# A change to a kernel

A Trainium2 kernel in raw Bass. Each change is traced through the code before it is run; then its result is given, and at the end why.

## The inputs

From the reference program:

~~~python
kernel_name = 'mk_gnn_ffn_d1_gnn_r8_1b2186'
_drawn_inputs = setup_inputs
def setup_inputs(seed: int=0):
    np.random.seed(seed)
    _w = jnp.asarray
    def _rec_inputs():
        import jax
        import jax.numpy as jnp
        _gk = jax.random.key(seed)
        x = -0.0002117 + 1 * jax.random.normal(jax.random.fold_in(_gk, 1), (6250, 256), jnp.float32)
        src = jax.random.randint(jax.random.fold_in(_gk, 2), (100000,), 0, 6250, jnp.int32)
        dst = jax.random.randint(jax.random.fold_in(_gk, 3), (100000,), 0, 6250, jnp.int32)
        _o = jnp.argsort(dst, stable=True)
        src = src[_o]
        dst = dst[_o]
        return (x, src, dst)
    x, src, dst = _rec_inputs()
    def _L0_gnn_setup():
        import jax, jax.numpy as jnp
        import numpy as np
        NEG = -1000.0
        SLOPE = 0.01
        N_NODES, N_EDGES, D_IN, D_OUT, N_HEADS = (12500, 200000, 256, 64, 4)
        key = jax.random.key(seed)
        k0, k1, k2, k3, k4 = jax.random.split(key, 5)
        h = jax.random.normal(k0, (N_NODES, D_IN), jnp.float32)
        src = jax.random.randint(k1, (N_EDGES,), 0, N_NODES)
        dst = jax.random.randint(k2, (N_EDGES,), 0, N_NODES)
        W = jax.random.normal(k3, (N_HEADS, D_IN, D_OUT), jnp.float32) / np.sqrt(D_IN)
        att = jax.random.normal(k4, (N_HEADS, 2 * D_OUT), jnp.float32) / np.sqrt(2.0 * D_OUT)
        return {'h': h, 'W': W, 'att': att, 'src': src, 'dst': dst}
    _L0_gnn_all = _L0_gnn_setup()
    _L0_gnn_in = {k: v for k, v in _L0_gnn_all.items() if k in ('W', 'att')}
    del _L0_gnn_all
    def _L0_ffn_setup():
        import jax, jax.numpy as jnp
        import numpy as np
        E = 8
        K = 2
        D = 256
        H = 512
        DOUT = 256
        EPS = 1e-05
        key = jax.random.key(seed)
        ks = jax.random.split(key, 9)
        s = 0.02
        return {'x': jax.random.normal(ks[0], (4, 1024, D), jnp.float32), 'gamma': 1.0 + 0.05 * jax.random.normal(ks[1], (D,), jnp.float32), 'beta': 0.05 * jax.random.normal(ks[2], (D,), jnp.float32), 'Wr': 0.01 * jax.random.normal(ks[3], (D, E), jnp.float32), 'br': jnp.zeros((E,), jnp.float32), 'W1': s * jax.random.normal(ks[4], (E, D, H), jnp.float32), 'b1': s * jax.random.normal(ks[5], (E, H), jnp.float32), 'W2': s * jax.random.normal(ks[6], (E, H, DOUT), jnp.float32), 'b2': s * jax.random.normal(ks[7], (E, DOUT), jnp.float32)}
    _L0_ffn_all = _L0_ffn_setup()
    _L0_ffn_in = {k: v for k, v in _L0_ffn_all.items() if k in ('gamma', 'beta', 'Wr', 'br', 'W1', 'b1', 'W2', 'b2')}
    del _L0_ffn_all
    return {'x': x, 'src': src, 'dst': dst, 'L0_gnn_W': _L0_gnn_in['W'], 'L0_gnn_att': _L0_gnn_in['att'], 'L0_ffn_gamma': _L0_ffn_in['gamma'], 'L0_ffn_beta': _L0_ffn_in['beta'], 'L0_ffn_Wr': _L0_ffn_in['Wr'], 'L0_ffn_br': _L0_ffn_in['br'], 'L0_ffn_W1': _L0_ffn_in['W1'], 'L0_ffn_b1': _L0_ffn_in['b1'], 'L0_ffn_W2': _L0_ffn_in['W2'], 'L0_ffn_b2': _L0_ffn_in['b2']}
def setup_inputs(seed=0):
    import zlib
    import numpy as np
    out = dict(_drawn_inputs(seed))
    spreads = {'L0_ffn_br': (0.0, 0.1)}
    factors = {'L0_ffn_gamma': 6.339, 'L0_ffn_beta': 5.221, 'L0_ffn_b1': 8.0, 'L0_ffn_b2': 4.402}
    for name, (base, spread) in spreads.items():
        noise = np.random.default_rng([zlib.crc32(name.encode()), seed]).standard_normal(out[name].shape)
        drawn = base * np.exp(spread * noise) if base else spread * noise
        out[name] = jnp.asarray(drawn.astype(out[name].dtype))
    for name, factor in factors.items():
        out[name] = (out[name] * factor).astype(out[name].dtype)
    return out
~~~

## The kernel

This version passes the check below. Parts that the changes do not touch are left out, as marked.

~~~python
from contextlib import ExitStack
import concourse.bass as bass
from concourse import mybir
P = 128
F32 = mybir.dt.float32
I32 = mybir.dt.int32
ALU = mybir.AluOpType
ACT = mybir.ActivationFunctionType
AX_X = mybir.AxisListType.X
DVE_ONLY = (mybir.EngineType.DVE,)
PE_ONLY = (mybir.EngineType.PE,)
WHY_IN_RANGE = "the table is clamped on the chip to the buffer's range"
N_NODES, N_EDGES = 6250, 100000
D = 256
HEADS, HD = 4, 64
HB = HD + 1
ROW = HEADS * HB + HEADS
E, TOPK, HID = 8, 2, 512
NT = -(-N_NODES // P) + 1
NP = NT * P
PAD_ROW = (NT - 1) * P
ET = -(-N_EDGES // P)
PAD_DST = 8191
SB = 32
NB = -(-(ET + NT - 2) // SB)
NB += NB % 2
STEPS = NB * SB
SJ = -(-(STEPS + 1) // P)
SP = SJ * P
ST_ = (TOPK * N_NODES + E * (P - 1)) // P
XB = 4
# ... lines 32 to 34 left out
BIG = 1e30
EPS = 1e-5
SLOPE, NEG = 0.01, -1000.0
class Chain:
    def __init__(self, eng, sem, base=0):
        self.eng, self.sem, self.base, self.n = eng, sem, base, 0
    def __call__(self, ins):
        self.n += 1
        ins.then_inc(self.sem, 1)
        self.eng.wait_ge(self.sem, self.base + self.n)
# ... lines 45 to 47 left out
    def sb(self, name, shape, dt=F32):
        return self.ctx.enter_context(self.nc.sbuf_tensor(name, shape, dt))
    def ps(self, name, shape):
        return self.ctx.enter_context(self.nc.psum_tensor(name, shape, F32))
    def sem(self, name):
        return self.ctx.enter_context(self.nc.semaphore(name))
# ... lines 54 to 72 left out
def step_table_phase(nc, K, dram, src, dst):
    CH = ET // 2
    with ExitStack() as ctx:
        m = Mem(nc, ctx)
        ends = m.sb("tile_ends", [1, 2, ET], I32)
# ... lines 78 to 87 left out
        idx = m.sb("step_rows_idx", [P, 3, SJ], I32)
        rows = m.sb("step_dst", [P, 3, SJ, P], I32)
# ... lines 90 to 96 left out
        dch, e_done, tbl_out = m.sem("dve_tbl"), m.sem("e_done"), m.sem("tbl_out")
# ... lines 98 to 131 left out
        def _(pool):
# ... lines 133 to 139 left out
            for j in range(SJ):
# ... lines 141 to 144 left out
                for out, table in ((rows[:, 1, j, :], dst), (srow[:, j, :], src)):
                    nc.gpsimd.indirect_dma_start(
                        out=out, out_offset=None, in_=table,
                        in_offset=bass.IndirectOffsetOnAxis(ap=e_int[:, j:j + 1], axis=0)).then_inc(rows_in, 16)
        @block.tensor
        def _(pe):
            pe.wait_ge(row_done, 1)
            for a in range(2):
                for c in range(2):
                    mm = nc.tensor.matmul(pb[:, 2 * a + c, 0:CH], K["ones"][0:1, :], row[0:1, a, c * CH:(c + 1) * CH],
# ... lines 155 to 161 left out
                nc.tensor.transpose(pt[:, n % 2, 0:P], source[:, n // 2, :], K["ident"][:]).then_inc(turned, 1)
        @block.vector
        def _(dve):
# ... lines 165 to 206 left out
def chain_table_phase(nc, K):
    with ExitStack() as ctx:
        m = Mem(nc, ctx)
        first = m.sb("first_loc", [1, NB])
        pf = m.ps("first_ps", [P, 512])
        dch, first_done, f_bc = m.sem("dve_ch"), m.sem("first_done"), m.sem("first_bcast")
        block = ctx.enter_context(nc.Block())
        @block.tensor
        def _(pe):
            pe.wait_ge(first_done, 1)
            nc.tensor.matmul(pf[:, 0:NB], K["ones"][0:1, :], first[:], start=True, stop=True).then_inc(f_bc, 1)
        @block.vector
        def _(dve):
            v = nc.vector
            link = Chain(dve, dch)
            v.tensor_copy(first[:], K["loc_dst"][0:1, 0:STEPS].rearrange("a (b k) -> a b k", k=SB)[:, :, 0]
                          ).then_inc(first_done, 1)
            for o, name in enumerate(("reset_fwd", "reset_bwd")):
                link(v.tensor_reduce(K["whole"][:, o, :], K[name][:], AX_X, ALU.min))
            link(v.tensor_scalar(K["goes_on"][:], K["reset_fwd"][0:1, :, 0], 0.0, None, ALU.is_equal))
            dve.wait_ge(f_bc, 1)
            link(v.tensor_scalar(K["first_node"][:], pf[:, 0:NB], K["iota_col"][:, 0:1], None, ALU.is_equal))
def mean_and_rstd(nc, dve, link, stats, mean, rstd, tmp, var_ready, std_ready, n):
# ... lines 230 to 239 left out
    v.tensor_scalar(rstd, tmp, 1.0 / D, None, ALU.mult).then_inc(var_ready, 1)
    dve.wait_ge(std_ready, n)
    link(v.reciprocal(rstd, rstd))
def node_phase(nc, K, dram, x, W, att):
    ZC = HEADS * HD
    CHUNKS = 5
    TC = NT // CHUNKS
    with ExitStack() as ctx:
# ... lines 248 to 258 left out
        dch, zch, att_bc, w_ready = m.sem("dve_n"), m.sem("dve_z"), m.sem("att_bc"), m.sem("w_ready")
# ... lines 260 to 264 left out
        def _(sp):
# ... lines 266 to 281 left out
        def _(pe):
            pe.sem_inc(xn_free, 2)
            pe.wait_ge(w_s, 16 * (HEADS + 1))
            pe.wait_ge(K["setup"], 1)
            nc.tensor.matmul(a_ps[:], K["ones"][0:1, :], att_in[:], start=True, stop=True).then_inc(att_bc, 1)
            pe.wait_ge(w_ready, 1)
            with pe.Fori(0, NT // 2) as i:
                for u in range(2):
                    pe.wait_ge(xn_done, i * 2 + (u + 1))
                    for k in range(2):
                        mm = nc.tensor.transpose(t_ps[:, u, k * P:(k + 1) * P], xn[:, u, k * P:(k + 1) * P],
                                                 K["ident"][:])
                    mm.then_inc(xt_done, 1)
                    pe.wait_ge(xt_copied, i * 2 + (u + 1))
                    pe.wait_ge(z_free, i * 2 + (u + 1))
                    for k in range(2):
                        mm = nc.tensor.matmul(z_ps[:, u, 0:ZC + 2 * HEADS], xT[:, u, k, :], w_all[:, k, :],
                                              start=(k == 0), stop=(k == 1))
                    mm.then_inc(z_done, 1)
        @block.scalar
        def _(act):
# ... lines 303 to 310 left out
        def _(dve):
            v = nc.vector
            link = Chain(dve, dch)
            dve.sem_inc(z_free, 2)
            link(v.memset(zrow[:], 1.0))
            link(v.memset(K["acc"][:], 0.0))
            dve.sem_inc(K["setup"], 1)
# ... lines 318 to 325 left out
            dve.sem_inc(w_ready, 1)
            for c in range(CHUNKS):
                dve.wait_ge(x_in[c], 16)
                with dve.Fori(c * TC, (c + 1) * TC) as t:
                    v.bn_stats(stats[:, bass.ds(t, 1), :].rearrange("p a c -> p (a c)"),
                               xr[:, bass.ds(t, 1), :].rearrange("p a c -> p (a c)")).then_inc(stats_done, 1)
            dve.wait_ge(stats_done, NT)
            mean_and_rstd(nc, dve, link, stats[:], mean[:], rstd[:], tmp[:], var_ready, std_ready, 1)
            def normalise(t, u, count):
                dve.wait_ge(xt_done, count) if count is not None else None
                v.tensor_scalar(xn[:, u], xr[:, bass.ds(t, 1), :].rearrange("p a c -> p (a c)"),
                                mean[:, bass.ds(t, 1)], rstd[:, bass.ds(t, 1)],
                                ALU.subtract, ALU.mult).then_inc(xn_done, 1)
# ... lines 339 to 342 left out
            def take_rows(t, u, i):
# ... lines 344 to 346 left out
                v.tensor_copy(zrow[:, u, 0:HEADS * HB].rearrange("p (h f) -> p h f", h=HEADS)[:, :, 0:HD],
                              z_ps[:, u, 0:ZC].rearrange("p (h f) -> p h f", h=HEADS)).then_inc(zch, 1)
                v.tensor_copy(zrow[:, u, HEADS * HB:], z_ps[:, u, ZC:ZC + HEADS]).then_inc(zch, 1)
                v.tensor_copy(K["ed"][:, bass.ds(t, 1), :].rearrange("p a h -> p (a h)"),
                              z_ps[:, u, ZC + HEADS:ZC + 2 * HEADS]).then_inc(z_free, 1)
                dve.wait_ge(zch, t * 2 + 2)
                dve.sem_inc(z_copied, 1)
# ... lines 354 to 356 left out
            with dve.Fori(1, NT // 2 - 1) as i:
# ... lines 358 to 363 left out
def lasting(nc, ctx):
    m = Mem(nc, ctx)
    return {
        "ident": m.sb("ident", [P, P]), "iota_row": m.sb("iota_row", [P, P]), "iota_col": m.sb("iota_col", [P, 1]),
        "ones": m.sb("ones", [P, P]), "eps": m.sb("eps", [P, 1]), "setup": m.sem("setup"),
        "acc": m.sb("acc", [P, NT, HEADS * HB]),
    }
def graph_tables(nc, ctx):
    m = Mem(nc, ctx)
    return {
        "step_node": m.sb("step_node", [1, STEPS + SB], I32),
        "loc_dst": m.sb("loc_dst", [P, SP]),
        "src_idx": m.sb("src_idx", [P, SP], I32),
        "reset_fwd": m.sb("reset_fwd", [P, NB, P]),
        "reset_bwd": m.sb("reset_bwd", [P, NB, P]),
        "whole": m.sb("whole", [P, 2, NB]),
        "goes_on": m.sb("goes_on", [1, NB]), "first_node": m.sb("first_node", [P, NB]),
        "ed": m.sb("ed", [P, NT, HEADS]),
    }
def expert_buffers(nc, ctx):
    m = Mem(nc, ctx)
    return {
        "w1": m.sb("w1_all", [P, 2, E * HID]), "w2": m.sb("w2_all", [P, 4, E * D]),
        "b1": m.sb("b1_all", [P, E * HID]), "b2": m.sb("b2_all", [P, E * D]), "weights_in": m.sem("weights_in"),
        "tile_expert": m.sb("tile_expert", [1, STX], I32), "slot_w": m.sb("slot_w", [STX, P]),
        "xn_now": m.sb("xn_now", [P, 2, D]),
    }
def edge_phase(nc, K, dram):
# ... lines 392 to 398 stand in the diff
        onehot = m.sb("onehot", [P, 2, SB, P])
# ... lines 400 to 406 stand in the diff
        init = m.sb("chain_init", [P, 2])
        mx4, dl4, g4 = m.sb("mx4", [1, HEADS]), m.sb("dl4", [1, HEADS]), m.sb("g4", [1, HEADS])
# ... lines 409 to 415 stand in the diff
        issuing = m.sem("edge_gathers_issuing")
        oh_built, oh_free, oht_ps, oht_sb, oht_free = (m.sem("oh_built"), m.sem("oh_free"), m.sem("oht_ps"),
                                                       m.sem("oht_sb"), m.sem("oht_free"))
        ed_done, dch = m.sem("ed_done"), m.sem("dve_edge")
        sc_ready, sc_turned, ends_ready, ends_turned = (m.sem("sc_ready"), m.sem("sc_turned"), m.sem("ends_ready"),
                                                        m.sem("ends_turned"))
        chain_ready, init_done, dl_ready, g_done, enter_ready = (m.sem("chain_ready"), m.sem("init_done"), m.sem("dl_ready"),
# ... lines 423 to 453 stand in the diff
                    mm = nc.tensor.transpose(t_ps[:, g % 2, q * P:(q + 1) * P], onehot[:, u, g * 4 + q, :], ident)
                mm.then_inc(oht_ps, 1)
            def dst_scores(b, g, node):
                pe.wait_ge(oht_sb, b * G4 + (g + 1))
                for q in range(4):
                    k = g * 4 + q
                    mm = nc.tensor.matmul(ed_ps[:, k * HEADS:(k + 1) * HEADS], onehot_t[:, g % 2, q, :],
                                          K["ed"][:, bass.ds(node[k % 8], 1), :].rearrange("p a h -> p (a h)"),
                                          start=True, stop=True)
                mm.then_inc(ed_done, 1)
            def nodes_of(b, g):
# ... lines 465 to 470 stand in the diff
                turn_group(0, 0, g)
# ... lines 472 to 638 stand in the diff
    NR = NT * E
    KT = TOPK * NT
    acc, table = K["acc"], dram["slot_table"]
    with ExitStack() as ctx:
        m = Mem(nc, ctx)
        xin = m.sb("x_chunk", [P, 2, TC, D])
        stats, mean, rstd, tmp = (m.sb("stats2", [P, NT, 6]), m.sb("mean2", [P, NT]), m.sb("rstd2", [P, NT]),
                                  m.sb("ln_tmp2", [P, NT]))
        den, den2 = m.sb("den", [P, NT, HEADS]), m.sb("den2", [P, NT, HEADS])
        att = m.sb("att_out", [P, 2, D])
        gam, bet, br_b = m.sb("gamma_b", [P, D]), m.sb("beta_b", [P, D]), m.sb("br_b", [P, E])
        wr = m.sb("wr", [P, 2, E])
        xT = m.sb("xT2", [P, 2, 2, P])
        lg, lg2 = m.sb("logits", [P, NT, E]), m.sb("logits2", [P, NT, E])
        iota_e, valid = m.sb("iota_expert", [P, E]), m.sb("valid", [P, NT])
        tok_f, tok_i = m.sb("token_f", [P, NT]), m.sb("token_i", [P, NT], I32)
        best, which = m.sb("best", [P, TOPK, NT]), m.sb("which", [P, TOPK, NT])
# ... lines 656 to 660 left out
        pos, pos_i = m.sb("pos", [P, TOPK, NT]), m.sb("pos_i", [P, NT, TOPK], I32)
        wgt, pay = m.sb("wgt", [P, TOPK, NT]), m.sb("payload", [P, NT, TOPK, 2], I32)
        pay_now, pos_now = m.sb("pay_now", [P, 2, TOPK, 2], I32), m.sb("pos_now", [P, 2, TOPK], I32)
        before = m.sb("before", [P, P])
        blank = m.sb("blank_slots", [STX, P, 2], I32)
# ... lines 666 to 670 left out
        dch, x1_done, x1_out, made = m.sem("dve_t"), m.sem("x1_done"), m.sem("x1_out"), m.sem("made")
# ... lines 672 to 676 left out
        issuing = m.sem("slot_scatters_issuing")
        now_c, scat, gb, norm_c = m.sem("now_c"), m.sems("scattered", 2), m.sem("gb"), m.sem("norm_c")
        block = ctx.enter_context(nc.Block())
        def tile(t):
            return acc[:, bass.ds(t, 1), 0:D].rearrange("p a f -> p (a f)")
        @block.sync
        def _(sp):
# ... lines 684 to 686 left out
            for o, a in ((gam, gamma), (bet, beta), (br_b, br)):
                sp.dma_start(o[:], a.rearrange("(o d) -> o d", o=1).broadcast_to([P, a.shape[0]])
# ... lines 689 to 697 left out
            for c in range(CHUNKS):
                sp.wait_ge(x_used, (c + 1) * TC)
                sp.dma_start(out[c * TC * P:(c + 1) * TC * P, :].rearrange("(t p) d -> p t d", p=P),
                             acc[:, c * TC:(c + 1) * TC, 0:D]).then_inc(x1_out, 16)
            with sp.Fori(0, NT // 2) as i:
                for u in range(2):
                    sp.wait_ge(norm_c, i * 2 + (u + 1))
                    sp.dma_start(dram["xn"][bass.ds((i * 2 + u) * P, P), :], M["xn_now"][:, u]).then_inc(xn_out[u], 16)
# ... lines 706 to 710 left out
        def _(pool):
# ... lines 712 to 716 left out
            pool.sem_inc(made, 1)
# ... lines 718 to 726 left out
            pool.sem_inc(made, 1)
            pool.wait_ge(pay_done, 1)
            pool.wait_ge(blank_out, 16)
            def scatter_pair(i):
                for u in range(2):
                    if not isinstance(i, int):
                        pool.wait_ge(scat[u], i * (16 * TOPK))
                    g.tensor_copy(pay_now[:, u].rearrange("p k c -> p (k c)"),
                                  pay[:, bass.ds(i * 2 + u, 1)].rearrange("p a k c -> p (a k c)")).then_inc(now_c, 1)
# ... lines 736 to 738 left out
                    pool.sem_inc(issuing, 1)
                    for k in range(TOPK):
                        g.indirect_dma_start(out=table, in_=pay_now[:, u, k, :], in_offset=None,
                                             out_offset=bass.IndirectOffsetOnAxis(ap=pos_now[:, u, k:k + 1], axis=0)
# ... lines 743 to 749 left out
        def _(pe):
            pe.wait_ge(small_in, 64)
            with pe.Fori(0, NT // 2) as i:
                for u in range(2):
                    pe.wait_ge(norm_c, i * 2 + (u + 1))
                    for k in range(2):
                        mm = nc.tensor.transpose(t_ps[:, u, k * P:(k + 1) * P], M["xn_now"][:, u, k * P:(k + 1) * P],
                                                 K["ident"][:])
                    mm.then_inc(xt_done, 1)
                    pe.wait_ge(xt_cp, i * 2 + (u + 1))
                    pe.wait_ge(l_free, i * 2 + (u + 1))
                    for k in range(2):
                        mm = nc.tensor.matmul(l_ps[:, u, 0:E], xT[:, u, k, :], wr[:, k, :], start=(k == 0),
                                              stop=(k == 1))
                    mm.then_inc(l_done, 1)
            pe.wait_ge(oh_done, 1)
            pe.wait_ge(made, 2)
            for k in range(TOPK):
                rhs = oh[:, k].rearrange("p t e -> p (t e)")
                nc.tensor.matmul(r_ps[:, k, 0:NR], before[:], rhs, start=True, stop=True)
                mm = nc.tensor.matmul(r_ps[:, 2 + k, 0:NR], K["ones"][:], rhs, start=True, stop=True)
            mm.then_inc(r_done, 1)
        @block.scalar
        def _(act):
# ... lines 774 to 792 left out
            nc.scalar.activation(wgt[:, 1, :], wgt[:, 1, :], ACT.Exp).then_inc(ex_out, 1)
            act.wait_ge(w_in, 16 * 8)
        @block.vector
        def _(dve):
            v = nc.vector
            link = Chain(dve, dch)
            dve.sem_inc(l_free, 2)
# ... lines 800 to 803 left out
            for c in range(CHUNKS):
                dve.wait_ge(x_in[c % 2], 16 * (c // 2 + 1))
                with dve.Fori(0, TC) as i:
                    t = i + c * TC
                    a = acc[:, bass.ds(t, 1), :].rearrange("p a (h f) -> p (a h) f", h=HEADS)
                    v.tensor_tensor(att[:, 0].rearrange("p (h f) -> p h f", h=HEADS), a[:, :, 0:HD],
                                    den[:, bass.ds(t, 1), :].rearrange("p a h -> p (a h)").unsqueeze(2)
                                    .broadcast_to([P, HEADS, HD]), ALU.mult).then_inc(ach, 1)
                    dve.wait_ge(ach, t + 1)
                    v.tensor_tensor(tile(t), att[:, 0], xin[:, c % 2, bass.ds(i, 1), :].rearrange("p a d -> p (a d)"),
                                    ALU.add).then_inc(x_used, 1)
# ... lines 815 to 881 left out
            link(v.tensor_tensor_scan(ctl[:], K["ones"][:, 0:E], ntl[:], 0.0, ALU.mult, ALU.add))
# ... lines 883 to 919 left out
        raw_in, dch, rawf_done, s_t, ready = (m.sem("raw_in"), m.sem("dve_x"), m.sem("rawf"), m.sem("s_t"),
                                              m.sem("slots_ready"))
        ic, gath, scat = m.sem("idx_c"), m.sems("xg_in", XB), m.sem("y_added")
# ... lines 923 to 926 left out
        y_free, issuing = m.sem("y_free"), m.sem("indirect_issuing")
# ... lines 928 to 1064 left out
def build(nc, x, src, dst, W, att, gamma, beta, Wr, br, W1, b1, W2, b2, out):
    def scratch(name, shape, dt):
        return nc.dram_tensor(name, shape, dt, kind="Internal").ap()
    dram = {
        "z_table": scratch("z_table", (NP, ROW), F32), "xn": scratch("xn_rows", (NP, D), F32),
        "step_edge_tile": scratch("step_edge_tile", (SP + 2,), I32),
        "step_node_tile": scratch("step_node_tile", (SP,), I32), "flags": scratch("step_flags", (2, SP, P), F32),
        "slot_table": scratch("slot_table", ((STX + 2 * TOPK) * P, 2), I32),
    }
    with ExitStack() as ctx:
        K = lasting(nc, ctx)
# ... lines 1076 to 1082 left out
        M = expert_buffers(nc, ctx)
# ... lines 1084 to 1109 left out
~~~

## The check

Each version is built for the chip and then run in the instruction-level simulator with its race detector on. The run must end, and the outputs must be finite and agree with the reference within bounds. A version can fail by a data race, a semaphore race, a deadlock, NaN or inf, wrong values, a read of memory that it has not written, or a refusal by the build. The simulator fills memory that was never written with NaN and refuses most reads of bytes that still belong to an earlier tile.

## Change 1, to the kernel above

~~~diff
--- before.py
+++ after.py
@@ -392,7 +392,9 @@
     G4 = SB // 4
     S8 = SB // 8
     HK = HEADS * (SB + 1)
-    Y = 4
+    YG = 4
+    Y = 2 * YG
+    GROUPS = SB // YG
     with ExitStack() as ctx:
         m = Mem(nc, ctx)
         rows = m.sb("edge_rows", [P, 2, SB, ROW])
@@ -400,7 +402,8 @@
         onehot_t = m.sb("onehot_t", [P, 2, 4, P])
         idx = m.sb("edge_idx", [P, 2, SB], I32)
         sc, sc2 = m.sb("scores", [P, HEADS, SB]), m.sb("scores2", [P, HEADS, SB])
-        fwd, bwd, top = m.sb("fwd", [P, P]), m.sb("bwd", [P, P]), m.sb("top", [P, P])
+        fwd, bwd = m.sb("fwd", [P, P]), m.sb("bwd", [P, P])
+        top = sc2[:].rearrange("p h k -> p (h k)")
         ends = m.sb("chain_in", [1, 2, 2, HK])
         chain = m.sb("chain_max", [1, 2, HK])
         enter = m.sb("chain_enter", [1, 2, P])
@@ -409,7 +412,7 @@
         node_scale = m.sb("node_scale", [P, HEADS])
         whole_now = m.sb("whole_now", [P, 2])
         wt = m.sb("weights", [P, 2, HEADS, SB])
-        y = m.sb("weighted", [P, Y, HEADS * HB])
+        y = m.sb("weighted", [P, 2, YG, HEADS * HB])
         t_ps, ed_ps, e_ps = m.ps("oh_ps", [P, 2, 512]), m.ps("ed_ps", [P, 512]), m.ps("e_ps", [P, 512])
         small, out_ps = m.ps("small_ps", [P, 512]), m.ps("out_ps", [P, 2, 512])
         gath, rows_free, idx_c = m.sems("gathered", 2), m.sem("rows_free"), m.sem("idx_copied")
@@ -423,31 +426,39 @@
                                                     m.sem("g_done"), m.sem("enter_ready"))
         gm_ready, gm_bc, x_ready, x_turned, w_done = (m.sem("gm_ready"), m.sem("gm_bc"), m.sem("x_ready"),
                                                       m.sem("x_turned"), m.sem("w_done"))
-        y_ready, mm_done, acc_done = m.sem("y_ready"), m.sem("mm_done"), m.sem("acc_done")
+        y_ready, mm_done = m.sem("y_ready"), m.sem("mm_done")
         sums_ok = m.sem("sums_ok")
+        prev_node = m.sb("last_node_before", [1, NB], I32)
+        dmain, prepared = m.sem("dve_steps"), m.sem("edge_prepared")
+        stage_over = m.sem("stage_over")
+        BUILD = {0: (0, 1), 1: (2, 3)}
+        SCORES, MAXIMA, CHAINS, ENTER, SCALE = 3, 4, 5, 6, 7
+        TURN = {0: "T0 T1", 1: "D0 T2 D1 T3 D2 T4", 2: "D3 T5 D4 T6 D5 T7", 3: "D6 D7"}
+        T_SCORES, T_ENDS, T_ENTER, T_WEIGHTS = 3, 4, 5, 6
         block = ctx.enter_context(nc.Block())
         def heads(ap):
             return ap.rearrange("a (h k) -> a h k", h=HEADS)
         @block.gpsimd
         def _(pool):
-            pool.sem_inc(rows_free, 2)
+            Q = SB // 4
+            pool.sem_inc(rows_free, 7)
             with pool.Fori(0, NB // 2) as i:
                 for u in range(2):
-                    pool.wait_ge(rows_free, i * 2 + (u + 1))
-                    nc.gpsimd.tensor_copy(idx[:, u], K["src_idx"][:, bass.ds(i * (2 * SB) + u * SB, SB)]
-                                          ).then_inc(idx_c, 1)
-                    pool.wait_ge(idx_c, i * 2 + (u + 1))
-                    pool.sem_inc(issuing, 1)
-                    for k in range(SB):
-                        nc.gpsimd.indirect_dma_start(
-                            out=rows[:, u, k, :], out_offset=None, in_=dram["z_table"],
-                            in_offset=bass.IndirectOffsetOnAxis(ap=idx[:, u, k:k + 1], axis=0)
-                        ).then_inc(gath[u], 16)
+                    for q in range(4):
+                        pool.wait_ge(rows_free, i * 8 + (4 * u + q + 1))
+                        if q == 0:
+                            nc.gpsimd.tensor_copy(idx[:, u], K["src_idx"][:, bass.ds(i * (2 * SB) + u * SB, SB)]
+                                                  ).then_inc(idx_c, 1)
+                            pool.wait_ge(idx_c, i * 2 + (u + 1))
+                        pool.sem_inc(issuing, 1)
+                        for k in range(q * Q, (q + 1) * Q):
+                            nc.gpsimd.indirect_dma_start(
+                                out=rows[:, u, k, :], out_offset=None, in_=dram["z_table"],
+                                in_offset=bass.IndirectOffsetOnAxis(ap=idx[:, u, k:k + 1], axis=0)
+                            ).then_inc(gath[u], 16)
         @block.tensor
         def _(pe):
             ident = K["ident"][:]
-            pe.sem_inc(oht_free, 2)
-            pe.sem_inc(oh_free, 2)
             def turn_group(b, u, g):
                 pe.wait_ge(oh_built, b * S8 + (g // 2 + 1))
                 for q in range(4):
@@ -465,6 +476,55 @@
                 return nc.values_load_multi_w_load_instructions(
                     K["step_node"][0:1, bass.ds(b * SB + g * 4, 8)], engines=PE_ONLY, min_val=0,
                     max_val=NT - 1, skip_runtime_bounds_check_because=WHY_IN_RANGE)[1]
+            def turn_scores(b):
+                pe.wait_ge(sc_ready, b + 1)
+                nc.tensor.transpose(e_ps[:, 0:P], sc[:].rearrange("p h k -> p (h k)"), ident).then_inc(sc_turned, 1)
+            def turn_ends(b):
+                pe.wait_ge(ends_ready, b * 2 + 2)
+                for o, col in enumerate((fwd[:, P - 1:P], bwd[:, 0:1])):
+                    nc.tensor.transpose(small[0:1, 2 * o * P:(2 * o + 1) * P], col, ident)
+                    mm = nc.tensor.transpose(small[0:1, (2 * o + 1) * P:(2 * o + 2) * P], whole_now[:, o:o + 1],
+                                             ident)
+                mm.then_inc(ends_turned, 1)
+            def turn_entering(b):
+                pe.wait_ge(enter_ready, b * 2 + 2)
+                for o in range(2):
+                    mm = nc.tensor.matmul(small[:, o:o + 1], enter[0:1, o], K["ones"][0:1, 0:1], start=True,
+                                          stop=True)
+                mm.then_inc(init_done, 1)
+            def turn_weights(b):
+                pe.wait_ge(gm_ready, b + 1)
+                nc.tensor.matmul(small[:, 0:HEADS], K["ones"][0:1, :], g4[:], start=True, stop=True
+                                 ).then_inc(gm_bc, 1)
+                pe.wait_ge(x_ready, b + 1)
+                nc.tensor.transpose(e_ps[:, 0:P], top, ident).then_inc(x_turned, 1)
+            def steps(b, u, ahead):
+                node = None
+                for g in range(GROUPS):
+                    pe.wait_ge(y_ready, b * GROUPS + (g + 1))
+                    for k in range(g * YG, (g + 1) * YG):
+                        if k:
+                            pe.wait_ge(sums_ok, b * SB + (k + 1))
+                        nc.tensor.matmul(out_ps[:, u, 0:HEADS * HB], onehot[:, u, k, :], y[:, g % 2, k % YG],
+                                         start=(k == 0), stop=True, skip_group_check=True).then_inc(mm_done, 1)
+                    if not ahead:
+                        continue
+                    for op in TURN.get(g, "").split():
+                        n = int(op[1:])
+                        if op[0] == "T":
+                            turn_group(b + 1, 1 - u, n)
+                        else:
+                            if n % 2 == 0:
+                                node = nodes_of(b + 1, n)
+                            dst_scores(b + 1, n, node)
+                    if g == T_SCORES:
+                        turn_scores(b + 1)
+                    if g == T_ENDS:
+                        turn_ends(b + 1)
+                    if g == T_ENTER:
+                        turn_entering(b + 1)
+                    if g == T_WEIGHTS:
+                        turn_weights(b + 1)
             pe.sem_inc(mm_done, Y)
             node = None
             for g in range(G4):
@@ -472,167 +532,194 @@
                 if g % 2 == 0:
                     node = nodes_of(0, g)
                 dst_scores(0, g, node)
-            with pe.Fori(0, NB // 2) as i:
-                for u in range(2):
-                    b = i * 2 + u
-                    pe.wait_ge(sc_ready, b + 1)
-                    nc.tensor.transpose(e_ps[:, 0:P], sc[:].rearrange("p h k -> p (h k)"), ident).then_inc(sc_turned, 1)
-                    pe.wait_ge(ends_ready, b * 2 + 2)
-                    for o, col in enumerate((fwd[:, P - 1:P], bwd[:, 0:1])):
-                        nc.tensor.transpose(small[0:1, 2 * o * P:(2 * o + 1) * P], col, ident)
-                        mm = nc.tensor.transpose(small[0:1, (2 * o + 1) * P:(2 * o + 2) * P], whole_now[:, o:o + 1],
-                                                 ident)
-                    mm.then_inc(ends_turned, 1)
-                    pe.wait_ge(enter_ready, b * 2 + 2)
-                    for o in range(2):
-                        mm = nc.tensor.matmul(small[:, o:o + 1], enter[0:1, o], K["ones"][0:1, 0:1], start=True,
-                                              stop=True)
-                    mm.then_inc(init_done, 1)
-                    pe.wait_ge(gm_ready, b + 1)
-                    nc.tensor.matmul(small[:, 0:HEADS], K["ones"][0:1, :], g4[:], start=True, stop=True
-                                     ).then_inc(gm_bc, 1)
-                    pe.wait_ge(x_ready, b + 1)
-                    nc.tensor.transpose(e_ps[:, 0:P], top[:], ident).then_inc(x_turned, 1)
-                    for g in range(G4):
-                        for q in range(4):
-                            k = g * 4 + q
-                            pe.wait_ge(y_ready, b * SB + (k + 1))
-                            if k:
-                                pe.wait_ge(sums_ok, b * SB + k)
-                            nc.tensor.matmul(out_ps[:, u, 0:HEADS * HB], onehot[:, u, k, :], y[:, k % Y],
-                                             start=(k == 0), stop=True, skip_group_check=True).then_inc(mm_done, 1)
-                        if g:
-                            dst_scores(b + 1, g - 1, node)
-                        if g % 2 == 0:
-                            node = nodes_of(b + 1, g)
-                        turn_group(b + 1, 1 - u, g)
-                    dst_scores(b + 1, G4 - 1, node)
+            turn_scores(0)
+            turn_ends(0)
+            turn_entering(0)
+            turn_weights(0)
+            with pe.Fori(0, NB // 2 - 1) as i:
+                for u in range(2):
+                    steps(i * 2 + u, u, True)
+            steps(NB - 2, 0, True)
+            steps(NB - 1, 1, False)
         @block.scalar
         def _(act):
-            def copy_turned(b, groups):
-                for g in groups:
+            def weights_of(b, u):
+                for g in range(G4):
                     act.wait_ge(oht_ps, b * G4 + (g + 1))
-                    act.wait_ge(ed_done, b * G4 + (g - 1)) if not isinstance(b, int) else (
-                        act.wait_ge(ed_done, g - 1) if g >= 2 else None)
+                    if g >= 2 or not isinstance(b, int):
+                        act.wait_ge(ed_done, b * G4 + (g - 1))
                     nc.scalar.copy(onehot_t[:, g % 2].rearrange("p q n -> p (q n)"), t_ps[:, g % 2, :]
                                    ).then_inc(oht_sb, 1)
-            copy_turned(0, range(G4))
-            with act.Fori(0, NB // 2) as i:
-                for u in range(2):
-                    b = i * 2 + u
-                    act.wait_ge(dl_ready, b + 1)
-                    nc.scalar.activation(g4[:], dl4[:], ACT.Exp).then_inc(g_done, 1)
-                    act.wait_ge(x_turned, b + 1)
-                    nc.scalar.activation(wt[:, u].rearrange("p h k -> p (h k)"), e_ps[:, 0:P], ACT.Exp
-                                         ).then_inc(w_done, 1)
-                    copy_turned(b + 1, range(G4))
+                act.wait_ge(dl_ready, b + 1)
+                nc.scalar.activation(g4[:], dl4[:], ACT.Exp).then_inc(g_done, 1)
+                act.wait_ge(x_turned, b + 1)
+                nc.scalar.activation(wt[:, u].rearrange("p h k -> p (h k)"), e_ps[:, 0:P], ACT.Exp
+                                     ).then_inc(w_done, 1)
+            weights_of(0, 0)
+            with act.Fori(0, NB // 2 - 1) as i:
+                for u in range(2):
+                    weights_of(i * 2 + (u + 1), 1 - u)
+            act.wait_ge(ed_done, (NB - 1) * G4)
+            weights_of(NB - 1, 1)
         @block.vector
         def _(dve):
             v = nc.vector
-            PER = 26
-            def build_onehots(b, u, groups):
-                for g in groups:
-                    loc = K["loc_dst"][:, bass.ds(b * SB + g * 8, 8)]
-                    v.tensor_tensor(onehot[:, u, g * 8:(g + 1) * 8, :],
-                                    loc.unsqueeze(2).broadcast_to([P, 8, P]),
-                                    K["iota_row"][:].unsqueeze(1).broadcast_to([P, 8, P]),
-                                    ALU.is_equal).then_inc(oh_built, 1)
-            start = Chain(dve, dch)
-            start(v.memset(ends[:], -BIG))
-            dve.sem_inc(acc_done, 1)
-            build_onehots(0, 0, range(S8))
-            with dve.Fori(0, NB // 2) as i:
-                for u in range(2):
-                    b = i * 2 + u
-                    link = Chain(dve, dch, i * (2 * PER) + (u * PER + 1))
-                    link(v.tensor_copy(whole_now[:], K["whole"][:, :, bass.ds(b, 1)].rearrange("p o b -> p (o b)")))
-                    dve.wait_ge(ed_done, b * G4 + G4)
-                    dve.wait_ge(gath[u], i * (16 * SB) + 16 * SB)
-                    es = rows[:, u, :, HEADS * HB:ROW].rearrange("p k h -> p h k")
-                    link(v.tensor_tensor(sc2[:], ed_ps[:, 0:P].rearrange("p (k h) -> p h k", h=HEADS), es, ALU.add))
-                    link(v.scalar_tensor_tensor(out=sc[:], in0=sc2[:], scalar=SLOPE, in1=sc2[:], op0=ALU.mult,
-                                                op1=ALU.max))
-                    link(v.tensor_scalar(sc2[:], sc[:], 0.0, NEG, ALU.is_equal, ALU.mult))
-                    v.tensor_tensor(sc[:], sc[:], sc2[:], ALU.add).then_inc(sc_ready, 1)
-                    dve.wait_ge(sc_turned, b + 1)
-                    rf = K["reset_fwd"][:, bass.ds(b, 1), :].rearrange("p a i -> p (a i)")
-                    rb = K["reset_bwd"][:, bass.ds(b, 1), :].rearrange("p a i -> p (a i)")
-                    v.tensor_tensor_scan(fwd[:], rf, e_ps[:, 0:P], -BIG, ALU.add, ALU.max).then_inc(ends_ready, 1)
-                    v.tensor_tensor_scan(bwd[:, ::-1], rb, e_ps[:, 0:P][:, ::-1],
-                                         -BIG, ALU.add, ALU.max).then_inc(ends_ready, 1)
-                    dve.wait_ge(ends_turned, b + 1)
-                    for o in range(2):
-                        link(v.tensor_copy(
-                            ends[0:1, o].rearrange("a x (h k) -> a (x h) k", h=HEADS)[:, :, 1 - o:1 - o + SB],
-                            small[0:1, 2 * o * P:(2 * o + 2) * P].rearrange("a (x k) -> a x k", k=SB)))
-                    v.tensor_tensor_scan(chain[0:1, 0], ends[0:1, 0, 1], ends[0:1, 0, 0], -BIG, ALU.add, ALU.max
-                                         ).then_inc(chain_ready, 1)
-                    v.tensor_tensor_scan(chain[0:1, 1, ::-1], ends[0:1, 1, 1, ::-1], ends[0:1, 1, 0, ::-1], -BIG,
-                                         ALU.add, ALU.max).then_inc(chain_ready, 1)
-                    dve.wait_ge(chain_ready, b * 2 + 2)
-                    for o in range(2):
-                        v.tensor_copy(heads(enter[0:1, o]), heads(chain[0:1, o])[:, :, o:o + SB]
-                                      ).then_inc(enter_ready, 1)
-                    carry = heads(ends[0:1, 0, 0])[:, :, 0]
-                    link(v.tensor_tensor(mx4[:], carry, heads(chain[0:1, 1])[:, :, 0], ALU.max))
-                    link(v.tensor_tensor(dl4[:], carry, mx4[:], ALU.subtract))
-                    v.tensor_scalar(dl4[:], dl4[:], K["goes_on"][:, bass.ds(b, 1)], None, ALU.mult
-                                    ).then_inc(dl_ready, 1)
-                    link(v.tensor_copy(carry, heads(chain[0:1, 0])[:, :, SB]))
-                    dve.wait_ge(init_done, b + 1)
-                    link(v.tensor_copy(init[:], small[:, 0:2]))
-                    v.tensor_tensor_scan(fwd[:], rf, e_ps[:, 0:P], init[:, 0:1], ALU.add, ALU.max).then_inc(dch, 1)
-                    link.n += 1
-                    link(v.tensor_tensor_scan(bwd[:, ::-1], rb, e_ps[:, 0:P][:, ::-1], init[:, 1:2], ALU.add, ALU.max))
-                    dve.wait_ge(g_done, b + 1)
-                    v.tensor_scalar(g4[:], g4[:], 1.0, None, ALU.subtract).then_inc(gm_ready, 1)
-                    link(v.tensor_tensor(top[:], fwd[:], bwd[:], ALU.max))
-                    v.tensor_tensor(top[:], e_ps[:, 0:P], top[:], ALU.subtract).then_inc(x_ready, 1)
-                    dve.wait_ge(gm_bc, b + 1)
-                    link(v.tensor_scalar(node_scale[:], small[:, 0:HEADS], K["first_node"][:, bass.ds(b, 1)], 1.0,
-                                         ALU.mult, ALU.add))
-                    dve.wait_ge(w_done, b + 1)
-                    for k in range(SB + 1):
-                        if k < SB:
-                            dve.wait_ge(mm_done, b * SB + (k + 1))
-                            v.tensor_tensor(y[:, k % Y].rearrange("p (h f) -> p h f", h=HEADS),
-                                            rows[:, u, k, 0:HEADS * HB].rearrange("p (h f) -> p h f", h=HEADS),
-                                            wt[:, u, :, k:k + 1].broadcast_to([P, HEADS, HB]), ALU.mult
-                                            ).then_inc(y_ready, 1)
-                        j = k - 1
-                        if j >= 0 and j % 8 == 0 or k == 0:
-                            first = max(j, 0)
-                            if k == 0 or j:
-                                _, nodes = nc.values_load_multi_w_load_instructions(
-                                    K["step_node"][0:1, bass.ds(b * SB + first, 9)], engines=DVE_ONLY, min_val=0,
-                                    max_val=NT - 1, skip_runtime_bounds_check_because=WHY_IN_RANGE)
-                        sums = K["acc"][:, bass.ds(nodes[max(j, 0) % 8], 1), :]
-                        flat = sums.rearrange("p a f -> p (a f)")
-                        if k == 0:
-                            dve.wait_ge(acc_done, b + 1)
-                            link(v.tensor_tensor(sums.rearrange("p a (h f) -> p (a h) f", h=HEADS),
-                                                 sums.rearrange("p a (h f) -> p (a h) f", h=HEADS),
-                                                 node_scale[:].unsqueeze(2).broadcast_to([P, HEADS, HB]), ALU.mult))
-                        elif k < SB:
-                            with dve.If(nodes[j % 8] != nodes[j % 8 + 1]):
-                                dve.wait_ge(mm_done, b * SB + (j + 1 + Y))
-                                v.tensor_tensor(flat, out_ps[:, u, 0:HEADS * HB], flat, ALU.add)
-                                dve.drain()
-                                v.memset(out_ps[:, u, 0:HEADS * HB], 0.0)
-                                dve.drain().then_inc(sums_ok, 1)
-                            with dve.Else():
-                                dve.sem_inc(sums_ok, 1)
-                        else:
-                            dve.wait_ge(mm_done, b * SB + (SB + Y))
-                            v.tensor_tensor(flat, out_ps[:, u, 0:HEADS * HB], flat, ALU.add).then_inc(acc_done, 1)
+            PER = 14
+            def reset(o, b):
+                return K[("reset_fwd", "reset_bwd")[o]][:, bass.ds(b, 1), :].rearrange("p a i -> p (a i)")
+            def build_onehots(b, u, g):
+                loc = K["loc_dst"][:, bass.ds(b * SB + g * 8, 8)]
+                v.tensor_tensor(onehot[:, u, g * 8:(g + 1) * 8, :],
+                                loc.unsqueeze(2).broadcast_to([P, 8, P]),
+                                K["iota_row"][:].unsqueeze(1).broadcast_to([P, 8, P]),
+                                ALU.is_equal).then_inc(oh_built, 1)
+            def scores(b, u, link, gathered):
+                link(v.tensor_copy(whole_now[:], K["whole"][:, :, bass.ds(b, 1)].rearrange("p o b -> p (o b)")))
+                dve.wait_ge(ed_done, b * G4 + G4)
+                dve.wait_ge(gath[u], gathered)
+                es = rows[:, u, :, HEADS * HB:ROW].rearrange("p k h -> p h k")
+                link(v.tensor_tensor(sc2[:], ed_ps[:, 0:P].rearrange("p (k h) -> p h k", h=HEADS), es, ALU.add))
+                link(v.scalar_tensor_tensor(out=sc[:], in0=sc2[:], scalar=SLOPE, in1=sc2[:], op0=ALU.mult,
+                                            op1=ALU.max))
+                link(v.tensor_scalar(sc2[:], sc[:], 0.0, NEG, ALU.is_equal, ALU.mult))
+                v.tensor_tensor(sc[:], sc[:], sc2[:], ALU.add).then_inc(sc_ready, 1)
+            def maxima(b):
+                dve.wait_ge(sc_turned, b + 1)
+                v.tensor_tensor_scan(fwd[:], reset(0, b), e_ps[:, 0:P], -BIG, ALU.add, ALU.max
+                                     ).then_inc(ends_ready, 1)
+                v.tensor_tensor_scan(bwd[:, ::-1], reset(1, b), e_ps[:, 0:P][:, ::-1],
+                                     -BIG, ALU.add, ALU.max).then_inc(ends_ready, 1)
+            def chains(b, link):
+                dve.wait_ge(ends_turned, b + 1)
+                for o in range(2):
+                    link(v.tensor_copy(
+                        ends[0:1, o].rearrange("a x (h k) -> a (x h) k", h=HEADS)[:, :, 1 - o:1 - o + SB],
+                        small[0:1, 2 * o * P:(2 * o + 2) * P].rearrange("a (x k) -> a x k", k=SB)))
+                v.tensor_tensor_scan(chain[0:1, 0], ends[0:1, 0, 1], ends[0:1, 0, 0], -BIG, ALU.add, ALU.max
+                                     ).then_inc(chain_ready, 1)
+                v.tensor_tensor_scan(chain[0:1, 1, ::-1], ends[0:1, 1, 1, ::-1], ends[0:1, 1, 0, ::-1], -BIG,
+                                     ALU.add, ALU.max).then_inc(chain_ready, 1)
+                dve.wait_ge(chain_ready, b * 2 + 2)
+                for o in range(2):
+                    v.tensor_copy(heads(enter[0:1, o]), heads(chain[0:1, o])[:, :, o:o + SB]
+                                  ).then_inc(enter_ready, 1)
+                carry = heads(ends[0:1, 0, 0])[:, :, 0]
+                link(v.tensor_tensor(mx4[:], carry, heads(chain[0:1, 1])[:, :, 0], ALU.max))
+                link(v.tensor_tensor(dl4[:], carry, mx4[:], ALU.subtract))
+                v.tensor_scalar(dl4[:], dl4[:], K["goes_on"][:, bass.ds(b, 1)], None, ALU.mult
+                                ).then_inc(dl_ready, 1)
+                link(v.tensor_copy(carry, heads(chain[0:1, 0])[:, :, SB]))
+            def exponents(b, link):
+                dve.wait_ge(init_done, b + 1)
+                link(v.tensor_copy(init[:], small[:, 0:2]))
+                v.tensor_tensor_scan(fwd[:], reset(0, b), e_ps[:, 0:P], init[:, 0:1], ALU.add, ALU.max
+                                     ).then_inc(dch, 1)
+                link.n += 1
+                link(v.tensor_tensor_scan(bwd[:, ::-1], reset(1, b), e_ps[:, 0:P][:, ::-1], init[:, 1:2], ALU.add,
+                                          ALU.max))
+                dve.wait_ge(g_done, b + 1)
+                v.tensor_scalar(g4[:], g4[:], 1.0, None, ALU.subtract).then_inc(gm_ready, 1)
+                link(v.tensor_tensor(top, fwd[:], bwd[:], ALU.max))
+                v.tensor_tensor(top, e_ps[:, 0:P], top, ALU.subtract).then_inc(x_ready, 1)
+            def first_scale(b, link):
+                dve.wait_ge(gm_bc, b + 1)
+                link(v.tensor_scalar(node_scale[:], small[:, 0:HEADS], K["first_node"][:, bass.ds(b, 1)], 1.0,
+                                     ALU.mult, ALU.add))
+            def move_last(b, u, node, linked):
+                dve.wait_ge(mm_done, b * SB + Y)
+                flat = K["acc"][:, bass.ds(node, 1), :].rearrange("p a f -> p (a f)")
+                v.tensor_tensor(flat, out_ps[:, u, 0:HEADS * HB], flat, ALU.add).then_inc(dmain, 1)
+                dve.wait_ge(dmain, linked)
+            def load_nodes(tab, at, n):
+                return nc.values_load_multi_w_load_instructions(
+                    tab[0:1, bass.ds(at, n)], engines=DVE_ONLY, min_val=0, max_val=NT - 1,
+                    skip_runtime_bounds_check_because=WHY_IN_RANGE)[1]
+            def weigh(b, u, g):
+                dve.wait_ge(mm_done, b * SB + (g + 1) * YG)
+                ks = slice(g * YG, (g + 1) * YG)
+                v.tensor_tensor(y[:, g % 2].rearrange("p s (h f) -> p s h f", h=HEADS),
+                                rows[:, u, ks, 0:HEADS * HB].rearrange("p s (h f) -> p s h f", h=HEADS),
+                                wt[:, u, :, ks].rearrange("p h s -> p s h").unsqueeze(3)
+                                .broadcast_to([P, YG, HEADS, HB]), ALU.mult).then_inc(y_ready, 1)
+                if g % 2 and g > 2:
+                    dve.sem_inc(rows_free, 1)
+            def settle(b, u, g, nodes, at):
+                first = max(g * YG - 1, 0)
+                last = (g + 1) * YG - 1
+                with dve.If(nodes[first - at] != nodes[last - at]):
+                    for j in range(first, last):
+                        with dve.If(nodes[j - at] != nodes[j + 1 - at]):
+                            dve.wait_ge(mm_done, b * SB + (j + 1 + Y))
+                            flat = K["acc"][:, bass.ds(nodes[j - at], 1), :].rearrange("p a f -> p (a f)")
+                            v.tensor_tensor(flat, out_ps[:, u, 0:HEADS * HB], flat, ALU.add)
+                            dve.drain()
+                            v.memset(out_ps[:, u, 0:HEADS * HB], 0.0)
+                            dve.drain().then_inc(sums_ok, 1)
+                        with dve.Else():
                             dve.sem_inc(sums_ok, 1)
-                            dve.sem_inc(rows_free, 1)
-                        if k % 8 == 0 and k < SB:
-                            build_onehots(b + 1, 1 - u, range(k // 8, k // 8 + 1))
-                    while link.n < PER:
-                        link.n += 1
-                        dve.sem_inc(dch, 1)
-            dve.wait_ge(acc_done, NB + 1)
+                with dve.Else():
+                    dve.sem_inc(sums_ok, last - first)
+            def steps(b, u, ahead, gathered):
+                link = Chain(dve, dch, b * PER + (PER + 1))
+                for g in range(GROUPS):
+                    if g == 0:
+                        move_last(b, 1 - u, load_nodes(prev_node, b, 1)[0], b * 2 + 1)
+                        nodes, at = load_nodes(K["step_node"], b * SB, 8), 0
+                        sums = K["acc"][:, bass.ds(nodes[0], 1), :].rearrange("p a (h f) -> p (a h) f", h=HEADS)
+                        v.tensor_tensor(sums, sums, node_scale[:].unsqueeze(2).broadcast_to([P, HEADS, HB]), ALU.mult
+                                        ).then_inc(dmain, 1)
+                        dve.wait_ge(dmain, b * 2 + 2)
+                        dve.sem_inc(sums_ok, 1)
+                        dve.sem_inc(rows_free, 1)
+                    elif g % 2 == 0:
+                        at = g * YG - 1
+                        nodes = load_nodes(K["step_node"], b * SB + at, 9)
+                    settle(b, u, g, nodes, at)
+                    if g + 1 < GROUPS:
+                        weigh(b, u, g + 1)
+                    elif ahead:
+                        dve.wait_ge(w_done, b + 2)
+                        weigh(b + 1, 1 - u, 0)
+                    if not ahead:
+                        continue
+                    for o in BUILD.get(g, ()):
+                        build_onehots(b + 1, 1 - u, o)
+                    if g == SCORES:
+                        scores(b + 1, 1 - u, link, gathered)
+                    if g == MAXIMA:
+                        maxima(b + 1)
+                    if g == CHAINS:
+                        chains(b + 1, link)
+                    if g == ENTER:
+                        exponents(b + 1, link)
+                    if g == SCALE:
+                        first_scale(b + 1, link)
+                    dve.sem_inc(stage_over, 1)
+                assert not ahead or link.n == PER
+            link = Chain(dve, dch)
+            link(v.memset(ends[:], -BIG))
+            v.memset(out_ps[:, 1, :], 0.0).then_inc(prepared, 1)
+            v.memset(prev_node[:], 0).then_inc(prepared, 1)
+            dve.wait_ge(prepared, 2)
+            v.tensor_copy(prev_node[0:1, 1:NB],
+                          K["step_node"][0:1, SB - 1:(NB - 1) * SB:SB]).then_inc(prepared, 1)
+            dve.wait_ge(prepared, 3)
+            for g in range(S8):
+                build_onehots(0, 0, g)
+            link = Chain(dve, dch, 1)
+            scores(0, 0, link, 16 * SB)
+            maxima(0)
+            chains(0, link)
+            exponents(0, link)
+            first_scale(0, link)
+            dve.wait_ge(w_done, 1)
+            weigh(0, 0, 0)
+            with dve.Fori(0, NB // 2 - 1) as i:
+                for u in range(2):
+                    steps(i * 2 + u, u, True, i * (16 * SB) + 16 * SB * (u + 1))
+            steps(NB - 2, 0, True, 16 * SB * (NB // 2))
+            steps(NB - 1, 1, False, None)
+            move_last(NB, 1, load_nodes(K["step_node"], NB * SB - 1, 1)[0], NB * 2 + 1)
 def token_phase(nc, K, M, dram, x, gamma, beta, Wr, br, W1, b1, W2, b2, out):
     CHUNKS = 10
     TC = NT // CHUNKS
~~~

### Trace

1. The hunks in order.
   - Constants: `Y = 2 * YG` = 8, `GROUPS` = 8.
   - `top` becomes a view of `sc2`; `y` becomes [P, 2, 4, 260].
   - New `prev_node`, `dmain`, `prepared`, `stage_over` and the stage tables; `acc_done` goes.
   - Pool gathers by quarters, with `rows_free` starting at 7.
   - PE gets `turn_scores` … `turn_weights` and `steps`, and prepares block b+1 among block b's matmuls.
   - ACT: `weights_of` puts a block's copies before its two Exps.
   - DVE: `PER = 14`, staged helpers, group-wise `weigh`, nested `settle`, and `move_last` delayed into the next block.

2. Sizes. NT = 50, ET = 782, NB = 26, STEPS = 832, SP = 896. Every inner table is indexed below these: the largest node load is `b * SB + at` with b = 25, at = 27, n = 9, which ends at 835 of 864. `prev_node[0:1, 1:NB]` takes columns 31, 63, …, 799, which is 25 values.

3. Does SBUF still hold it? Bytes per partition:
   - Lasting: 3·512 + 8 + 52000 = 53544.
   - Tables: 3456 + 2·3584 + 26624 + 208 + 208 + 800 = 38464.
   - Edge: rows 67584, onehot 32768, onehot_t 4096, idx 256, scores 1024, fwd and bwd 1024, ends 2112, chain 1056, enter 1024, small items 80, wt 1024, y 8320, prev_node 104, in all 120472.
   - Sum: 212480. The Trainium skill's SBUF page gives about 208 KiB usable, 212992. A few hundred bytes stay free, and rounding small tensors to 32 bytes costs some 260. It fits narrowly; dropping the separate `top` is what makes room. PSUM is 2+1+1+1+2 = 7 banks as before.

4. `rows_free`. Pool waits for `i*8 + 4u + q + 1`: block 0 needs 1..4, block 1 needs 5..8. DVE adds one at g = 0 of each block and one at `weigh` 3, 5, 7. So value 8 comes from block 0's g = 0, and 9 from `weigh(0, 3)`, which frees quarter 0 of slot 0. Could that increment precede the reads, being a sequencer increment? `weigh(b,3)` first waits for mm_done b·32+16; less the initial 8, groups 0 and 1 are multiplied, so their `y` was written and their rows read. Groups 5 and 7 repeat this for quarters 1 and 2. Quarter 3 goes after `move_last`, which waits for all of the old block. The last need is 104 = 7 + 24·4 + 1, met in block 24.

5. `gath` waits. In the loop, u = 0 waits for `i*512 + 512` on gath[1] (block 2i+1), u = 1 for `i*512 + 1024` on gath[0] (block 2i+2); block 25 waits for 512·13. Each is the full count, and the next gather on that semaphore starts only after that wait. `idx[:, u]` is rewritten after the same point.

6. `sums_ok`. Each block gives 1 at g = 0, 3 from settle(0), and 4 from each of seven others: 32. Matmul k waits for `b*SB + k + 1`, that is 1 + k, so transition k−1 to k is settled. Matmul 0 has no such wait; does it overwrite unread sums? Its bank was last used by block b−2, read by `move_last` in `steps(b-1)` at g = 0 and awaited through `dmain`; `weigh(b, 0)` comes later, and PE waits for its y_ready. Closed.

7. `y` reuse. `weigh(b,g)` waits for `b*SB + (g+1)*YG`; less 8, that is all groups up to g−2, the last user of slot g % 2. For `weigh(b+1,0)` it is b·32 + 28, groups 0..6. Its operands are SBUF with three free dims (s, h, f), the third of the weights at step 0; the vector pages name three 3-D patterns for tensor_tensor.

8. Carry between blocks. `move_last(0, 1, …)` reads out_ps[1], zeroed before `prepared` reaches 3, and node 0 from the zeroed `prev_node`. Block b later adds the old sums to the old node, waits for dmain 2b+1, scales, waits for 2b+2. The old order, add then scale, holds. The final call uses 53 and column 831. `settle` skips a group when the nodes of steps `first` and `last` match; that relies on nodes not returning to an earlier value, as sorted edges give. The table's code is omitted.

9. Chain counts. scores has 4 links, chains 5, exponents 4 (one by `link.n += 1`), first_scale 1: 14 = PER. Bases are 1 for block 0 and 14b+15 for block b+1, after the opening memset. The assert holds.

10. Does `top` on `sc2` collide? `sc2` is last read by the add that sets sc_ready; exponents writes it after sc_turned. PE's transpose of it ends before w_done, which DVE awaits before `weigh(b+1,0)`, ahead of the next `scores`. `e_ps` goes scores, scans, weights; ACT reads it before w_done, and PE's next `turn_scores` follows y_ready of that block. `small` is reused only after a linked DVE read. `ed_ps` for b+1 starts after y_ready of b, issued later than scores(b).

11. Turns. T2 follows D0, which waits for copy 0, so t_ps slot 0 is read; T4 follows D2. ACT waits for ed_done `b*G4 + g - 1` before refilling onehot_t, and `(NB-1)*G4` before the last integer block. D3 uses the registers D2 loaded at n = 2; n = 4, 6 reload. onehot[1−u] is rebuilt after `move_last` saw all of block b−1's matmuls.

12. Could PE and DVE wait on each other? Stage 3: DVE's scores waits for D7; PE reaches it after group 3, which needs weigh(3) and settle(3), already past. PE then waits for sc_ready. Stage 4: group 4 needs weigh(4), done in stage 3; maxima needs the turn just issued. Stages 5 and 6 follow likewise: chains before turn_entering, exponents before turn_weights. At stage 7 settle needs group 7, which PE reaches after turn_weights; w_done needs only x_turned and ACT. T4 at PE stage 1 needs the third build, in DVE stage 1, which waits at most for group 1. No cycle appears. Prologue order matches on all engines.

13. Weighing. No fault was found. The riskiest new access is the delayed read of out_ps[1−u] in `move_last`, closed by `dve.wait_ge(mm_done, b * SB + Y)` and by y_ready before the bank is written again. The remaining doubts are the narrow space, the omitted step table and the nested branches at build. A pass is forecast.

Verdict before the run: it passes the check (chance of passing: 81 in 100).

### Result

The version passed the check.

## Why change 1 passed

A near version failed with a data race:

~~~text
RaceCondition: Single-core race (core 0)
WRITE(edge_rows) without proper synchronization with prior op READ(edge_rows) which is DVE instruction #371, but this WRITE is only synchronized with DVE instructions through #369. The current op is SDMA packets on SWDGE queue 0 (qPoolDynamic) engines 0,1,2,3,4,5,6,7,8,9,10,11,12,13,14,15 (#94 on engine 0).
Prior Instruction I-3410 : DVE TensorTensor wait:S[mm_done]>=R[DVE_tmp_3407] out=[dt.float32@weighted_set+520:[[1040, 128], [1, 260]]] in=[dt.float32@edge_rows_set+528:[[16896, 128], [1, 260]], dt.float32@weights_set+2:[[256, 128], [32, 4], [0, 65]]] op=AluOpType.mult  update:S[y_ready]++1
[cut]
~~~

From that version to this one (the hunks that bear on the fault; 7 others are left out):

~~~diff
--- before.py
+++ after.py
@@ -439,5 +442,5 @@
         def _(pool):
             Q = SB // 4
-            pool.sem_inc(rows_free, 8)
+            pool.sem_inc(rows_free, 7)
             with pool.Fori(0, NB // 2) as i:
                 for u in range(2):
@@ -627,31 +635,21 @@
                     tab[0:1, bass.ds(at, n)], engines=DVE_ONLY, min_val=0, max_val=NT - 1,
                     skip_runtime_bounds_check_because=WHY_IN_RANGE)[1]
-            def steps(b, u, ahead, gathered):
-                link = Chain(dve, dch, b * PER + (PER + 1))
-                dve.wait_ge(w_done, b + 1)
-                for k in range(SB):
-                    dve.wait_ge(mm_done, b * SB + (k + 1))
-                    v.tensor_tensor(y[:, k % Y].rearrange("p (h f) -> p h f", h=HEADS),
-                                    rows[:, u, k, 0:HEADS * HB].rearrange("p (h f) -> p h f", h=HEADS),
-                                    wt[:, u, :, k:k + 1].broadcast_to([P, HEADS, HB]), ALU.mult
-                                    ).then_inc(y_ready, 1)
-                    if k > Y and (k - Y + 1) % (SB // 4) == 0:
-                        dve.sem_inc(rows_free, 1)
-                    j = k - 1
-                    if k == 1:
-                        move_last(b, 1 - u, load_nodes(prev_node, b, 1)[0], b * 2 + 1)
-                        dve.sem_inc(rows_free, 1)
-                        dve.sem_inc(sums_ok, 1)
-                    if k and j % 8 == 0:
-                        nodes = load_nodes(K["step_node"], b * SB + j, 9)
-                    if k == 1:
-                        sums = K["acc"][:, bass.ds(nodes[0], 1), :].rearrange("p a (h f) -> p (a h) f", h=HEADS)
-                        v.tensor_tensor(sums, sums, node_scale[:].unsqueeze(2).broadcast_to([P, HEADS, HB]), ALU.mult
-                                        ).then_inc(dmain, 1)
-                        dve.wait_ge(dmain, b * 2 + 2)
-                    if k:
-                        with dve.If(nodes[j % 8] != nodes[j % 8 + 1]):
+            def weigh(b, u, g):
+                dve.wait_ge(mm_done, b * SB + (g + 1) * YG)
+                ks = slice(g * YG, (g + 1) * YG)
+                v.tensor_tensor(y[:, g % 2].rearrange("p s (h f) -> p s h f", h=HEADS),
+                                rows[:, u, ks, 0:HEADS * HB].rearrange("p s (h f) -> p s h f", h=HEADS),
+                                wt[:, u, :, ks].rearrange("p h s -> p s h").unsqueeze(3)
+                                .broadcast_to([P, YG, HEADS, HB]), ALU.mult).then_inc(y_ready, 1)
+                if g % 2 and g > 2:
+                    dve.sem_inc(rows_free, 1)
+            def settle(b, u, g, nodes, at):
+                first = max(g * YG - 1, 0)
+                last = (g + 1) * YG - 1
+                with dve.If(nodes[first - at] != nodes[last - at]):
+                    for j in range(first, last):
+                        with dve.If(nodes[j - at] != nodes[j + 1 - at]):
                             dve.wait_ge(mm_done, b * SB + (j + 1 + Y))
-                            flat = K["acc"][:, bass.ds(nodes[j % 8], 1), :].rearrange("p a f -> p (a f)")
+                            flat = K["acc"][:, bass.ds(nodes[j - at], 1), :].rearrange("p a f -> p (a f)")
                             v.tensor_tensor(flat, out_ps[:, u, 0:HEADS * HB], flat, ALU.add)
                             dve.drain()
@@ -660,16 +658,42 @@
                         with dve.Else():
                             dve.sem_inc(sums_ok, 1)
-                    if ahead and k in BUILD:
-                        build_onehots(b + 1, 1 - u, BUILD[k])
-                    if ahead and k == SCORES:
+                with dve.Else():
+                    dve.sem_inc(sums_ok, last - first)
+            def steps(b, u, ahead, gathered):
+                link = Chain(dve, dch, b * PER + (PER + 1))
+                for g in range(GROUPS):
+                    if g == 0:
+                        move_last(b, 1 - u, load_nodes(prev_node, b, 1)[0], b * 2 + 1)
+                        nodes, at = load_nodes(K["step_node"], b * SB, 8), 0
+                        sums = K["acc"][:, bass.ds(nodes[0], 1), :].rearrange("p a (h f) -> p (a h) f", h=HEADS)
+                        v.tensor_tensor(sums, sums, node_scale[:].unsqueeze(2).broadcast_to([P, HEADS, HB]), ALU.mult
+                                        ).then_inc(dmain, 1)
+                        dve.wait_ge(dmain, b * 2 + 2)
+                        dve.sem_inc(sums_ok, 1)
+                        dve.sem_inc(rows_free, 1)
+                    elif g % 2 == 0:
+                        at = g * YG - 1
+                        nodes = load_nodes(K["step_node"], b * SB + at, 9)
+                    settle(b, u, g, nodes, at)
+                    if g + 1 < GROUPS:
+                        weigh(b, u, g + 1)
+                    elif ahead:
+                        dve.wait_ge(w_done, b + 2)
+                        weigh(b + 1, 1 - u, 0)
+                    if not ahead:
+                        continue
+                    for o in BUILD.get(g, ()):
+                        build_onehots(b + 1, 1 - u, o)
+                    if g == SCORES:
                         scores(b + 1, 1 - u, link, gathered)
-                    if ahead and k == MAXIMA:
+                    if g == MAXIMA:
                         maxima(b + 1)
-                    if ahead and k == CHAINS:
+                    if g == CHAINS:
                         chains(b + 1, link)
-                    if ahead and k == ENTER:
+                    if g == ENTER:
                         exponents(b + 1, link)
-                    if ahead and k == SCALE:
+                    if g == SCALE:
                         first_scale(b + 1, link)
+                    dve.sem_inc(stage_over, 1)
                 assert not ahead or link.n == PER
             link = Chain(dve, dch)
~~~

The easiest place to break was the reuse of `edge_rows`. Pool waits for `i * 8 + (4 * u + q + 1)`, so blocks 0 and 1 need 1 to 8, and block 2's first quarter, which overwrites slot 0, needs 9. The rule is in the code: value 9 must stand for block 0's first quarter having been read.

DVE adds one at g = 0 of every block, after `move_last`, for the previous block's last quarter. Block 0 has no predecessor, so that increment frees nothing. `pool.sem_inc(rows_free, 7)` leaves room for it: it makes 8, and 9 comes from `weigh(0, 3)`, whose `mm_done` wait of 16, less the initial 8, means groups 0 and 1 are multiplied.

The near version began with `pool.sem_inc(rows_free, 8)` and made the same predecessor increment at `if k == 1:`. So 9 was reached before step 2 was weighed. The message fits: the unordered read, `edge_rows_set+528`, is 2 × 264, step 2 of slot 0, with `weights_set+2`. The gather was ordered only through DVE #369, the read was #371. The message does not print the block; block 0 is likely. Its later releases followed the matmuls, so the starting count is the cause.

On a chip. No chip run of this version is shown, and a pass in the simulator leaves that open.

The trace in hindsight. Step 4 decided it: it counted 7 plus block 0's increment as 8, and tied 9 to `weigh(0, 3)`.

Step 2 is false at "b = 25, at = 27, n = 9, which ends at 835 of 864": `at = g * YG - 1` is set for even g, so its largest value is 23 and the load ends at 832. The bound still holds.

Step 13 named the `out_ps` read as riskiest, while the near version broke on `rows_free`.

The result settles, for the build and simulator, the narrow space of step 3 and the nested branches. Step 3's rounding figure was a guess, and step 8's sorted nodes rested on left-out lines.

To carry over. When a per-block release is delayed into the next block, check that the semaphore's starting count leaves out the first block's release, which frees nothing, by running the first wait that reuses a slot.
